# A change to a kernel

A Trainium2 kernel in raw Bass. Each change is traced through the code before it is run; then its result is given, and at the end why.

## The inputs

From the reference program:

~~~python
kernel_name = 'mk_adj_resnorm_d2_adj_r2_33b544'
_drawn_inputs = setup_inputs
def setup_inputs(seed: int=0):
    np.random.seed(seed)
    _w = jnp.asarray
    def _rec_inputs():
        import jax
        import jax.numpy as jnp
        _gk = jax.random.key(seed)
        x = -0.000929 + 1 * jax.random.normal(jax.random.fold_in(_gk, 1), (8192, 128), jnp.float32)
        _a = jax.random.bernoulli(jax.random.fold_in(_gk, 2), 0.000244141, (8192, 8192))
        _a = jnp.logical_or(_a, jnp.swapaxes(_a, -1, -2))
        _a = jnp.logical_or(_a, jnp.eye(8192, dtype=bool))
        _af = _a.astype(jnp.float32)
        _af = _af * jax.random.uniform(jax.random.fold_in(_gk, 3), (8192, 8192), jnp.float32, 0.05, 1)
        adj = _af
        return (x, adj)
    x, adj = _rec_inputs()
    def _L0_gnn_setup():
        import jax, jax.numpy as jnp
        import numpy as np
        N = 4096
        IN_DIM = 128
        OUT_DIM = 128
        key = jax.random.key(seed)
        k1, k2, k3, k4 = jax.random.split(key, 4)
        X = jax.random.normal(k1, (N, IN_DIM), dtype=jnp.float32)
        A = jax.random.uniform(k2, (N, N), dtype=jnp.float32)
        limit = float(np.sqrt(6.0 / (IN_DIM + OUT_DIM)))
        W = jax.random.uniform(k3, (OUT_DIM, IN_DIM), dtype=jnp.float32, minval=-limit, maxval=limit)
        b = jnp.zeros((OUT_DIM,), dtype=jnp.float32)
        return {'X': X, 'A': A, 'W': W, 'b': b}
    _L0_gnn_all = _L0_gnn_setup()
    _L0_gnn_in = {k: v for k, v in _L0_gnn_all.items() if k in ('W', 'b')}
    del _L0_gnn_all
    def _L1_gnn_setup():
        import jax, jax.numpy as jnp
        import numpy as np
        N = 8192
        F_IN = 128
        F_OUT = 128
        K = 3
        key = jax.random.key(seed)
        k1, k2, k3 = jax.random.split(key, 3)
        x = jax.random.normal(k1, (N, F_IN), dtype=jnp.float32)
        L_tilde = jax.random.normal(k2, (N, N), dtype=jnp.float32) / jnp.sqrt(jnp.float32(N))
        weight = jax.random.normal(k3, (K, F_IN, F_OUT), dtype=jnp.float32) * (1.0 / np.sqrt(F_IN))
        bias = jnp.zeros((F_OUT,), dtype=jnp.float32)
        return {'x': x, 'L_tilde': L_tilde, 'weight': weight, 'bias': bias}
    _L1_gnn_all = _L1_gnn_setup()
    _L1_gnn_in = {k: v for k, v in _L1_gnn_all.items() if k in ('weight', 'bias')}
    del _L1_gnn_all
    return {'x': x, 'adj': adj, 'L0_gnn_W': _L0_gnn_in['W'], 'L0_gnn_b': _L0_gnn_in['b'], 'L1_gnn_weight': _L1_gnn_in['weight'], 'L1_gnn_bias': _L1_gnn_in['bias']}
def setup_inputs(seed=0):
    import zlib
    import numpy as np
    out = dict(_drawn_inputs(seed))
    spreads = {'L0_gnn_b': (0.0, 0.1), 'L1_gnn_bias': (0.0, 0.335)}
    factors = {}
    for name, (base, spread) in spreads.items():
        noise = np.random.default_rng([zlib.crc32(name.encode()), seed]).standard_normal(out[name].shape)
        drawn = base * np.exp(spread * noise) if base else spread * noise
        out[name] = jnp.asarray(drawn.astype(out[name].dtype))
    for name, factor in factors.items():
        out[name] = (out[name] * factor).astype(out[name].dtype)
    return out
~~~

## The kernel

This version passes the check below. Parts that the changes do not touch are left out, as marked.

~~~python
from contextlib import ExitStack
import concourse.bass as bass
from concourse import mybir
ALU = mybir.AluOpType
ACT = mybir.ActivationFunctionType
AX_X = mybir.AxisListType.X
F32 = mybir.dt.float32
F32R = mybir.dt.float32r
BF16 = mybir.dt.bfloat16
P = 128
Q = 32
NQ = P // Q
BLK = 1024
HALF = 512
CH = BLK // P
COLS_Q = BLK // NQ
GR = HALF // Q
TILE = HALF * BLK // P
STRIPS = HALF // P
DMAS = 4
GC = 2
NG = CH // GC
GSZ = GC * HALF
LN_EPS = 1e-5
def tri(n):
    return n * (n + 1) // 2
def build(nc, x, adj, w0, b0, w1, b1, out):
    N, D = x.shape
    NB = N // BLK
    assert D == P and adj.shape[0] == N and NB >= 4
    WITH = tri(NB)
    STRICT = tri(NB - 1)
    def q_1(i, j): return tri(i - 2) + (i - 1) + j
    def q_2(r, m): return STRICT + tri(r) + m
    def q_3(i, j): return STRICT + WITH + tri(i) + j
    def q_4(r, m): return STRICT + 2 * WITH + tri(r) + m
    def load_2(r, m): return NB * NB + tri(r) + m
    def load_3(i, j): return NB * NB + WITH + tri(i) + j
    def load_4(r, m): return NB * NB + 2 * WITH + tri(r) + m
    def a_1(i, j): return q_1(i, j)
    def a_2(r, m): return STRICT + tri(r) + m
    def a_3(i, j): return STRICT + WITH + tri(i - 1) + j
    def a_4(r, m): return 2 * STRICT + WITH + tri(r) + m
    def b_2(r, m): return tri(r - 1) + m
    def b_3(i, j): return STRICT + tri(i) + j
    with ExitStack() as ctx:
        def sb(name, shape, dt=F32):
            return ctx.enter_context(nc.sbuf_tensor(name, shape, dt))
        def ps(name, shape):
            return ctx.enter_context(nc.psum_tensor(name, shape, F32))
        def sem(name):
            return ctx.enter_context(nc.semaphore(name))
        nat = [sb(f"nat{h}", [P, TILE]) for h in range(2)]
        at = [sb(f"at{k}", [P, GSZ]) for k in range(2)]
        high = [sb(f"high{g}", [P, GSZ], F32R) for g in range(NG)]
        low = [sb(f"low{g}", [P, GSZ], F32R) for g in range(NG)]
        dx_t = sb("dx_t", [P, NB * BLK])
        x1 = sb("x1", [P, NB * BLK])
        part = sb("part", [P, NB * BLK])
        wa_h = sb("wa_h", [P, BLK], F32R)
        wa_l = sb("wa_l", [P, BLK], F32R)
        wb_h = sb("wb_h", [P, BLK], F32R)
        wb_l = sb("wb_l", [P, BLK], F32R)
        xrow = sb("xrow", [P, BLK])
        trow = sb("trow", [P, BLK])
# ... lines 66 to 73 left out
        ones_r = sb("ones_r", [P, P], F32R)
# ... lines 75 to 88 left out
        acc_a = ps("acc_a", [P, 2, HALF])
        acc_b = ps("acc_b", [P, 2, HALF])
# ... lines 91 to 98 left out
        turned = sem("turned")
        high_set = sem("high_set")
        low_dve = sem("low_dve")
        low_pool = sem("low_pool")
        used = sem("used")
        wa_high = sem("wa_high")
        wa_low = sem("wa_low")
        wb_high = sem("wb_high")
        wb_low = sem("wb_low")
        a_taken = [sem(f"a_taken{h}") for h in range(2)]
        b_taken = [sem(f"b_taken{h}") for h in range(2)]
# ... lines 110 to 119 left out
        p0_set = sem("p0_set")
# ... lines 121 to 131 left out
        u_read = sem("u_read")
# ... lines 133 to 140 left out
        DVE_CONST = 4 + NQ + NQ + 2
        def alone(wait):
            wait.then_inc(own_wait, 1)
        def blockof(t, i):
            return t[:, bass.ds(i * BLK, BLK)]
        def halfof(t, i, h):
            return t[:, bass.ds(i * BLK + h * HALF, HALF)]
        def per_chunk(t):
            return t.rearrange("p (b d) -> p b d", b=CH)
        def over_features(t):
            return t.unsqueeze(2).broadcast_to([P, CH, D])
        def over_chunks(t):
            return t.unsqueeze(1).broadcast_to([P, CH, D])
        def packed(t, h):
            return t[:].rearrange("p (b a c) -> p a b c", b=CH, a=NQ)[:, 2 * h:2 * h + 2]
        def in_order(t):
            return t.rearrange("p (a b c) -> p a b c", a=2, b=CH)
        def node_rows(t, i, a):
            return t[bass.ds(i * BLK + a * COLS_Q, COLS_Q), :].rearrange("(b c) d -> c b d", c=Q)
        def wait(engine, semaphore, value):
            if not isinstance(value, int) or value > 0:
                engine.wait_ge(semaphore, value)
        block = ctx.enter_context(nc.Block())
        @block.sync
        def _(sp):
# ... lines 166 to 168 left out
            sp.dma_start(bias1[:], b1.partition_broadcast(P)).then_inc(const_in, 16)
            def free(h, blocks):
                if not isinstance(blocks, int) or blocks > 0:
                    alone(sp.wait_ge(nat_free[h], blocks))
            def square(i, j, blocks):
                for h in range(2):
                    free(h, blocks)
                    for a in range(NQ):
                        src = adj[bass.ds(i * BLK + h * HALF, HALF), bass.ds(j * BLK + a * COLS_Q, COLS_Q)]
                        dst = nat[h][Q * a:Q * a + Q, :].rearrange("r (g c) -> r g c", g=GR)
                        sp.dma_start(dst, src.rearrange("(g r) c -> r g c", r=Q)).then_inc(tile_in[h], 16)
            def strips(i, j, blocks):
                for h in range(2):
                    free(h, blocks)
                    for s in range(STRIPS):
                        src = adj[bass.ds(i * BLK + h * HALF + s * P, P), bass.ds(j * BLK, BLK)]
                        sp.dma_start(nat[h][:, s * BLK:(s + 1) * BLK], src).then_inc(tile_in[h], 16)
            strips(0, 0, 0)
            with sp.Fori(1, NB) as j:
# ... lines 188 to 203 left out
        def _(pool):
            nc.gpsimd.memset(ident[:], 0.0).then_inc(pool_const, 1)
            nc.gpsimd.memset(neg_half[:], -0.5).then_inc(pool_const, 1)
            pool.wait_ge(pool_const, 2)
            nc.gpsimd.affine_select(out=ident[:], in_=ident[:], compare_op=ALU.not_equal, fill=1.0, base=0,
                                    pattern=[[-1, P]], channel_multiplier=1).then_inc(pool_const, 1)
            def load_x(i):
                for a in range(NQ):
                    dst = xrow[Q * a:Q * a + Q, :].rearrange("c (b d) -> c b d", b=CH)
                    pool.dma_start(dst, node_rows(x, i, a)).then_inc(xrow_in, 16)
            def power(dst, src, signal):
                nc.gpsimd.tensor_tensor(dst[:], src[:], neg_half[:], ALU.pow).then_inc(signal, 1)
            def low_group(q, h, g):
                pool.wait_ge(high_set, 2 * NG * q + NG * h + g + 1)
                nc.gpsimd.tensor_tensor(low[g][:], at[g % 2][:], high[g][:].bitcast(F32), ALU.subtract).then_inc(low_pool, 1)
            def low_half(w_h, w_l, src, row, half, w_high, w_low, blocks):
                alone(pool.wait_ge(w_high, 2 * blocks + half + 1))
                part_ = slice(half * HALF, (half + 1) * HALF)
                nc.gpsimd.tensor_tensor(w_l[:, part_], halfof(src, row, half), w_h[:, part_].bitcast(F32),
                                        ALU.subtract).then_inc(w_low, 1)
            def low_block(q, row, a=None, b=None):
                for half in range(2):
                    low_group(q, 0, 2 * half + 1)
                    if a is not None:
                        low_half(wa_h, wa_l, dx_t, row, half, wa_high, wa_low, a)
                    if b is not None:
                        low_half(wb_h, wb_l, x1, row, half, wb_high, wb_low, b)
                low_group(q, 1, 1)
                low_group(q, 1, 3)
            load_x(0)
            pool.wait_ge(safe_set, 1)
            power(root, safe, root_set)
            pool.wait_ge(dx_set, 1)
            load_x(1)
            low_block(0, 0, a=0)
            pool.wait_ge(safe_set, 2)
            power(root, safe, root_set)
            with pool.Fori(2, NB) as i:
                alone(pool.wait_ge(dx_set, i))
                load_x(i)
                with pool.Fori(0, i) as j:
                    low_block(q_1(i, j), j, a=a_1(i, j))
                pool.wait_ge(safe_set, i + 1)
                power(root, safe, root_set)
            pool.wait_ge(dx_set, NB)
            load_x(NB - 1)
            low_block(q_2(0, 0), NB - 1, a=a_2(0, 0))
            pool.wait_ge(var_set, 1)
            power(rstd, var, rstd_set)
            pool.wait_ge(xrow_read, 1)
            load_x(NB - 2)
            low_block(q_2(1, 0), NB - 1, a=a_2(1, 0), b=b_2(1, 0))
            low_block(q_2(1, 1), NB - 2, a=a_2(1, 1))
            with pool.Fori(2, NB) as r:
                low_block(q_2(r, 0), NB - 1, a=a_2(r, 0), b=b_2(r, 0))
                pool.wait_ge(var_set, r)
                power(rstd, var, rstd_set)
                alone(pool.wait_ge(xrow_read, r))
                load_x(NB - 1 - r)
                with pool.Fori(1, r) as m:
                    low_block(q_2(r, m), NB - 1 - m, a=a_2(r, m), b=b_2(r, m))
                low_block(q_2(r, r), NB - 1 - r, a=a_2(r, r))
            pool.wait_ge(var_set, NB)
            power(rstd, var, rstd_set)
            low_block(q_3(0, 0), 0, b=b_3(0, 0))
# ... lines 269 to 274 left out
            def finish(r):
                pool.wait_ge(var_set, NB + r + 1)
                power(rstd, var, rstd_set)
                alone(pool.wait_ge(y_set, r + 1))
                for a in range(NQ):
                    src = z[Q * a:Q * a + Q, :].rearrange("c (b d) -> c b d", b=CH)
                    pool.dma_start(node_rows(out, NB - 1 - r, a), src).then_inc(y_out, 16)
            low_block(q_4(0, 0), NB - 1, a=a_4(0, 0))
            with pool.Fori(1, NB) as r:
# ... lines 284 to 287 left out
            finish(NB - 1)
            pool.wait_ge(y_out, 16 * NQ * NB)
        @block.scalar
        def _(act):
            def copy(dst, src):
                return nc.scalar.activation(dst, src, ACT.Copy)
            def high_group(q, h, g, first=False):
                act.wait_ge(turned, 2 * NG * q + NG * h + g + 1)
                if h == 1 or not first:
                    act.wait_ge(used, 2 * NG * q + NG * (h - 1) + g + 1)
                copy(high[g][:], at[g % 2][:]).then_inc(high_set, 1)
            def high_half(w_h, src, row, half, w_high, last):
                if last is not None:
                    act.wait_ge(used, 2 * NG * last + NG + 2 * half + 2)
                part_ = slice(half * HALF, (half + 1) * HALF)
                copy(w_h[:, part_], halfof(src, row, half)).then_inc(w_high, 1)
            def high_block(q, row, a=None, b=None, first=False, between=None):
                for half in range(2):
                    for g in (2 * half, 2 * half + 1):
                        high_group(q, 0, g, first)
                    if a is not None:
                        high_half(wa_h, dx_t, row, half, wa_high, a if a is not False else None)
                    if b is not None:
                        high_half(wb_h, x1, row, half, wb_high, b if b is not False else None)
                act.sem_inc(nat_free[0], 1)
                if between is not None:
                    between()
                for g in range(NG):
                    high_group(q, 1, g)
                act.sem_inc(nat_free[1], 1)
            ups = up_sum[:].rearrange("p (s j) -> p s j", j=NB)
            def strips(i, j):
                for h in range(2):
                    act.wait_ge(tile_in[h], 16 * DMAS * (NB * i + j + 1))
                    for s in range(STRIPS):
                        strip = nat[h][:, s * BLK:(s + 1) * BLK]
                        last = nc.scalar.activation(strip, strip, ACT.Copy,
                                                    accum_out=ups[:, STRIPS * h + s, bass.ds(j, 1)])
                    last.then_inc(nat_free[h], 1)
            def take_h(i, h):
                act.wait_ge(used, 2 * NG * q_1(i, i) - NG + NG * h)
                copy(halfof(part, i, h), acc_a[:, h]).then_inc(a_taken[h], 1)
            act.wait_ge(dve_const, DVE_CONST)
            with act.Fori(0, NB) as j:
                strips(0, j)
            def row_1(i, first):
                act.wait_ge(dx_set, i)
                copy(ups[:, :, bass.ds(i - 1, 1)], zero_s[:].unsqueeze(2)).then_inc(up_zeroed, 1)
                if first:
                    high_block(0, 0, a=False, first=True)
                else:
                    with act.Fori(0, i) as j:
                        high_block(q_1(i, j), j, a=q_1(i, j) - 1)
                take_h(i, 0)
                take_h(i, 1)
                with act.Fori(i, NB) as j:
                    strips(i, j)
            row_1(1, True)
            with act.Fori(2, NB) as i:
                row_1(i, False)
            def take_b(r):
                act.wait_ge(p0_set, 2 * r + 2)
                for h in range(2):
                    copy(halfof(part, NB - 1 - r, h), acc_b[:, h]).then_inc(b_taken[h], 1)
            act.wait_ge(dx_set, NB)
            high_block(q_2(0, 0), NB - 1, a=q_2(0, 0) - 1)
            act.wait_ge(x1_set, 1)
            high_block(q_2(1, 0), NB - 1, a=q_2(1, 0) - 1, b=False)
            high_block(q_2(1, 1), NB - 2, a=q_2(1, 1) - 1)
            with act.Fori(2, NB) as r:
                high_block(q_2(r, 0), NB - 1, a=q_2(r, 0) - 1, b=q_2(r, 0) - 2, between=lambda: take_b(r - 1))
                with act.Fori(1, r) as m:
                    act.wait_ge(x1_set, m + 1)
                    high_block(q_2(r, m), NB - 1 - m, a=q_2(r, m) - 1, b=q_2(r, m) - 1)
                high_block(q_2(r, r), NB - 1 - r, a=q_2(r, r) - 1)
            take_b(NB - 1)
            def take_t(i):
                act.wait_ge(t_ps, i + 1)
                copy(blockof(dx_t, i), s0[:]).then_inc(t_set, 1)
                act.wait_ge(t_set, i + 1)
            def take_u(i):
                act.wait_ge(p0_set, 2 * NB + 2 * i + 2)
                for h in range(2):
                    copy(halfof(part, i, h), acc_a[:, h]).then_inc(a_taken[h], 1)
            def take_both(i):
                take_u(i)
                take_t(i)
            act.wait_ge(x1_set, NB)
            high_block(q_3(0, 0), 0, b=q_3(0, 0) - 2)
            take_t(0)
            high_block(q_3(1, 0), 0, a=q_3(1, 0) - 2, b=q_3(1, 0) - 1)
            high_block(q_3(1, 1), 1, b=q_3(1, 1) - 1)
            with act.Fori(2, NB) as i:
                high_block(q_3(i, 0), 0, a=q_3(i, 0) - 2, b=q_3(i, 0) - 1, between=lambda: take_both(i - 1))
                with act.Fori(1, i) as j:
                    high_block(q_3(i, j), j, a=q_3(i, j) - 1, b=q_3(i, j) - 1)
                high_block(q_3(i, i), i, b=q_3(i, i) - 1)
            take_both(NB - 1)
            def stage_rows(r):
                if not isinstance(r, int):
                    act.wait_ge(out_ps, r)
                copy(xrow[:], blockof(x1, NB - 1 - r)).then_inc(rows_set, 1)
                copy(trow[:], blockof(dx_t, NB - 1 - r)).then_inc(rows_set, 1)
            def take_rows(r):
                act.wait_ge(rows_ps, 2 * r + 1)
                copy(xrow[:], s0[:]).then_inc(p12_set, 1)
                act.wait_ge(rows_ps, 2 * r + 2)
                copy(trow[:], s1[:]).then_inc(p12_set, 1)
            act.wait_ge(xrow_read, NB)
            high_block(q_4(0, 0), NB - 1, a=q_4(0, 0) - 2)
# ... lines 398 to 406 left out
        def _(dve):
            nc.vector.memset(zero_s[:], 0.0).then_inc(dve_const, 1)
            nc.vector.memset(zeros[:], 0.0).then_inc(dve_const, 1)
            nc.vector.memset(ones_r[:].bitcast(F32), 1.0).then_inc(dve_const, 1)
            nc.vector.memset(blockof(part, 0), 0.0).then_inc(dve_const, 1)
            for q in range(NQ):
                nc.vector.memset(same_q[q][:], 0.0).then_inc(dve_const, 1)
# ... lines 414 to 421 left out
            nc.vector.tensor_copy(w0t[:], s1[:, 0:D]).then_inc(dve_const, 1)
            def own_order(signal, start):
                count = [0]
                def step(ins):
                    count[0] += 1
                    ins.then_inc(signal, 1)
                    dve.wait_ge(signal, start + count[0])
                return step
            def turn(q, h, g, first=False):
                before = 2 * NG * q + NG * h + g - 2
                if not (first and h == 0 and g < 2):
                    dve.wait_ge(high_set, before + 1)
                    if g % 2:
                        dve.wait_ge(low_pool, NG * q + NG // 2 * h + g // 2)
                    else:
                        dve.wait_ge(low_dve, NG * q + NG // 2 * h + g // 2)
                src = nat[h][:].rearrange("p (g b c) -> p g b c", g=GR, b=CH)[:, :, GC * g:GC * (g + 1)]
                dst = at[g % 2][:].rearrange("p (b g r) -> p g b r", b=GC, g=GR)
                nc.vector.transpose(dst, src).then_inc(turned, 1)
            def low_group(q, h, g):
                dve.wait_ge(high_set, 2 * NG * q + NG * h + g + 1)
                nc.vector.tensor_tensor(low[g][:], at[g % 2][:], high[g][:].bitcast(F32), ALU.subtract).then_inc(low_dve, 1)
            def tile(q, h, blocks, first=False):
                dve.wait_ge(tile_in[h], 16 * DMAS * (blocks + 1))
                for g in range(0, NG, 2):
                    turn(q, h, g, first)
                    turn(q, h, g + 1, first)
                    low_group(q, h, g)
            def both(q, blocks, first=False):
                for h in range(2):
                    tile(q, h, blocks, first)
            STEPS1 = NQ + 3
            def row_1(i):
                step = own_order(steps1, STEPS1 * i)
                lower = not isinstance(i, int) or i > 0
                if lower:
                    for h in range(2):
                        dve.wait_ge(used, 2 * NG * q_1(i, i) - NG + NG * h)
                        if not isinstance(i, int):
                            dve.wait_ge(deg_ps, i)
                        nc.vector.tensor_copy(packed(p0, h), in_order(acc_b[:, h])).then_inc(low_taken, 1)
                for h in range(2):
                    dve.wait_ge(nat_free[h], NB * i + NB)
                if lower:
                    dve.wait_ge(up_zeroed, i)
                nc.vector.tensor_reduce(up1[:], ups, AX_X, ALU.add).then_inc(sums_set, 1)
                dve.wait_ge(deg_ps, i + 1)
                for a in range(NQ):
                    rows = slice(Q * a, Q * a + Q)
                    step(nc.vector.tensor_scalar(deg[rows, :], s1[rows, CH * a:CH * a + CH], 1.0, None, ALU.add))
                if lower:
                    step(nc.vector.tensor_tensor(deg[:], deg[:], s1[:, 2 * GR:2 * GR + CH], ALU.add))
                else:
                    step(nc.vector.tensor_scalar(deg[:], deg[:], 0.0, None, ALU.add))
                step(nc.vector.tensor_scalar(is0[:], deg[:], 0.0, None, ALU.is_equal))
                nc.vector.tensor_tensor(safe[:], deg[:], is0[:], ALU.add).then_inc(safe_set, 1)
                dve.wait_ge(safe_set, i + 1)
                step(nc.vector.tensor_scalar(is0[:], is0[:], -1.0, 1.0, ALU.mult, ALU.add))
                dve.wait_ge(root_set, i + 1)
                d_i = dcol[:, bass.ds(i * CH, CH)]
                nc.vector.tensor_tensor(d_i, root[:], is0[:], ALU.mult).then_inc(d_set, 1)
                dve.wait_ge(d_set, i + 1)
                dve.wait_ge(xrow_in, 16 * NQ * (i + 1))
                nc.vector.tensor_tensor(per_chunk(blockof(dx_t, i)), per_chunk(xrow[:]), over_features(d_i),
                                        ALU.mult).then_inc(dx_set, 1)
# ... lines 487 to 490 left out
            with dve.Fori(2, NB) as i:
                with dve.Fori(0, i) as j:
                    both(q_1(i, j), NB * i + j)
                row_1(i)
            def norm(step, rows, dst, signal, first=0):
                step(nc.vector.tensor_reduce(mean[:], per_chunk(z[:]), AX_X, ALU.add))
                step(nc.vector.tensor_scalar(mean[:], mean[:], 1.0 / D, None, ALU.mult))
                step(nc.vector.tensor_tensor(per_chunk(z[:]), per_chunk(z[:]), over_features(mean[:]), ALU.subtract))
                step(nc.vector.tensor_tensor(p0[:], z[:], z[:], ALU.mult))
                step(nc.vector.tensor_reduce(var[:], per_chunk(p0[:]), AX_X, ALU.add))
                nc.vector.tensor_scalar(var[:], var[:], 1.0 / D, LN_EPS, ALU.mult, ALU.add).then_inc(var_set, 1)
                dve.wait_ge(rstd_set, rows + 1)
                nc.vector.tensor_tensor(per_chunk(dst), per_chunk(z[:]), over_features(rstd[:]),
                                        ALU.mult).then_inc(signal, 1)
                alone(dve.wait_ge(signal, rows + 1 - first))
            STEPS2 = 6
            def h_half(r, h):
                alone(dve.wait_ge(used, 2 * NG * q_2(r, r) + NG + NG * h))
                nc.vector.tensor_tensor(packed(p0, h), in_order(acc_a[:, h]), in_order(halfof(part, NB - 1 - r, h)),
                                        ALU.add).then_inc(p0_set, 1)
            def norm_0(r):
                step = own_order(steps2, STEPS2 * r)
                i = NB - 1 - r
                dve.wait_ge(z_ps, r + 1)
                nc.vector.tensor_tensor(per_chunk(z[:]), per_chunk(s0[:]), over_features(dcol[:, bass.ds(i * CH, CH)]),
                                        ALU.mult).then_inc(s0_read, 1)
                dve.wait_ge(s0_read, r + 1)
                dve.wait_ge(xrow_in, 16 * NQ * (NB + r + 1))
                nc.vector.tensor_tensor(z[:], z[:], xrow[:], ALU.add).then_inc(xrow_read, 1)
                dve.wait_ge(xrow_read, r + 1)
                step(nc.vector.tensor_tensor(per_chunk(z[:]), per_chunk(z[:]), over_chunks(bias0[:]), ALU.add))
                norm(step, r, blockof(x1, i), x1_set)
            for h in range(2):
                dve.wait_ge(a_taken[h], NB - 1)
            both(q_2(0, 0), load_2(0, 0))
            h_half(0, 0)
            h_half(0, 1)
            dve.wait_ge(p0_set, 2)
            nc.vector.memset(blockof(part, NB - 1), 0.0).then_inc(part_zero, 1)
            norm_0(0)
            both(q_2(1, 0), load_2(1, 0))
# ... lines 532 to 543 left out
            def t_half(i, h):
                if not isinstance(i, int) or i > 0:
                    dve.wait_ge(t_ps, i)
                alone(dve.wait_ge(used, 2 * NG * q_3(i, i) + NG + NG * h))
                nc.vector.tensor_tensor(packed(p0, h), in_order(acc_b[:, h]), in_order(halfof(part, i, h)),
                                        ALU.add).then_inc(p0_set, 1)
            dve.wait_ge(part_zero, 1)
            for h in range(2):
                dve.wait_ge(b_taken[h], NB - 1)
            both(q_3(0, 0), load_3(0, 0))
            t_half(0, 0)
            t_half(0, 1)
            dve.wait_ge(p0_set, 2 * NB + 2)
            nc.vector.memset(blockof(part, 0), 0.0).then_inc(part_zero, 1)
            both(q_3(1, 0), load_3(1, 0))
            both(q_3(1, 1), load_3(1, 1))
# ... lines 560 to 569 left out
            def u_half(r, h):
                alone(dve.wait_ge(used, 2 * NG * q_4(r, r) + NG + NG * h))
                nc.vector.tensor_tensor(packed(p0, h), in_order(acc_a[:, h]), in_order(halfof(part, NB - 1 - r, h)),
                                        ALU.add).then_inc(u_read, 1)
            def t2(r):
                dve.wait_ge(u_read, 2 * r + 2)
                dve.wait_ge(p12_set, 2 * r + 1)
                nc.vector.scalar_tensor_tensor(out=p0[:], in0=p0[:], scalar=2.0, in1=xrow[:], op0=ALU.mult,
                                               op1=ALU.subtract).then_inc(t2_set, 1)
            def norm_1(r):
                step = own_order(steps4, STEPS4 * r)
                dve.wait_ge(out_ps, r + 1)
                if not isinstance(r, int) or r > 0:
                    dve.wait_ge(y_out, 16 * NQ * r)
                nc.vector.tensor_tensor(z[:], s0[:], blockof(x1, NB - 1 - r), ALU.add).then_inc(s0_read, 1)
                dve.wait_ge(s0_read, NB + r + 1)
                step(nc.vector.tensor_tensor(per_chunk(z[:]), per_chunk(z[:]), over_chunks(bias1[:]), ALU.add))
                norm(step, NB + r, z[:], y_set, NB)
            dve.wait_ge(t_ps, NB)
            dve.wait_ge(part_zero, 2)
            for h in range(2):
                dve.wait_ge(a_taken[h], 2 * NB - 2)
            both(q_4(0, 0), load_4(0, 0))
            def row_4(r):
                u_half(r - 1, 0)
                tile(q_4(r, 0), 0, load_4(r, 0))
                u_half(r - 1, 1)
                t2(r - 1)
                tile(q_4(r, 0), 1, load_4(r, 0))
                norm_1(r - 1)
                with dve.Fori(1, r + 1) as m:
                    both(q_4(r, m), load_4(r, m))
# ... lines 602 to 609 left out
        def _(pe):
            def chunk(t, b):
                return t[:, b * P:(b + 1) * P]
            def clear(acc, h):
                for b in range(HALF // P):
                    pe.matmul(acc[:, h, b * P:(b + 1) * P], zeros[:], zeros[:], start=(b == 0), stop=False,
                              skip_group_check=True)
            def add(to, w, m, stop=False):
                return pe.matmul(to, w, m, start=False, stop=stop, skip_group_check=True)
            def tile(q, h, a=None, b=None, sums=False, diagonal=False):
                for g in range(NG):
                    pe.wait_ge(high_set, 2 * NG * q + NG * h + g + 1)
                    pe.wait_ge(low_pool if g % 2 else low_dve, NG * q + NG // 2 * h + g // 2 + 1)
                    for acc, w_h, w_l, w_low, blocks in ((acc_b, wb_h, wb_l, wb_low, b), (acc_a, wa_h, wa_l, wa_low, a)):
                        if blocks is None:
                            continue
                        if h == 0 and g % 2 == 0:
                            pe.wait_ge(w_low, 2 * blocks + g // 2 + 1)
                        for c in range(GC):
                            ch = GC * g + c
                            cols = slice(c * HALF, (c + 1) * HALF)
                            if diagonal:
                                to = acc[:, h].rearrange("p (a b c) -> p a b c", a=2, b=CH)[:, :, ch]
                                eye = ident_r[:, 2 * Q * h:2 * Q * (h + 1)].rearrange("p (a c) -> p a c", a=2)
                                add(to, chunk(w_h, ch), eye)
                                add(to, chunk(w_l, ch), eye)
                            add(acc[:, h], chunk(w_h, ch), high[g][:, cols])
                            add(acc[:, h], chunk(w_l, ch), high[g][:, cols])
                            last = add(acc[:, h], chunk(w_h, ch), low[g][:, cols], stop=True)
                    if sums:
                        for c in range(GC):
                            cols = slice(c * HALF, (c + 1) * HALF)
                            add(acc_b[:, h], ones_r[:], high[g][:, cols])
                            last = add(acc_b[:, h], ones_r[:], low[g][:, cols], stop=True)
                    last.then_inc(used, 1)
            pe.wait_ge(const_in, 16 * 4)
            pe.wait_ge(pool_const, 3)
            pe.transpose(s1[:, 0:D], z[:, 0:D], ident[:]).then_inc(w0_turned, 1)
            pe.wait_ge(dve_const, DVE_CONST)
            def degrees(i):
                pe.wait_ge(sums_set, i + 1)
                for q in range(NQ):
                    to = s1[:, 0:2 * GR].rearrange("p (s q) -> p q s", q=NQ)[:, q]
                    mm = pe.matmul(to, same_q[q][:], up1[:], start=(q == 0), stop=(q == NQ - 1), skip_group_check=True)
                if not isinstance(i, int) or i > 0:
                    pe.wait_ge(low_taken, 2 * i)
                    for b in range(CH):
                        mm = add(s1[:, 2 * GR + b:2 * GR + b + 1], chunk(p0, b), ident[:, 0:1], stop=True)
                mm.then_inc(deg_ps, 1)
# ... lines 659 to 664 left out
            with pe.Fori(2, NB) as i:
                for h in range(2):
                    pe.wait_ge(a_taken[h], i - 1)
                    clear(acc_a, h)
                    pe.wait_ge(low_taken, 2 * i - 2)
# ... lines 670 to 674 left out
                degrees(i)
            def z_row(r):
                pe.wait_ge(p0_set, 2 * r + 2)
                if not isinstance(r, int) or r > 0:
                    pe.wait_ge(s0_read, r)
                for b in range(CH):
                    mm = pe.matmul(chunk(s0, b), chunk(p0, b), w0t[:], start=True, stop=True, skip_group_check=True)
                mm.then_inc(z_ps, 1)
            for h in range(2):
                pe.wait_ge(a_taken[h], NB - 1)
                clear(acc_a, h)
                tile(q_2(0, 0), h, a=a_2(0, 0), diagonal=True)
            z_row(0)
            for h in range(2):
                clear(acc_a, h)
                pe.wait_ge(low_taken, 2 * NB - 2)
                clear(acc_b, h)
                tile(q_2(1, 0), h, a=a_2(1, 0), b=b_2(1, 0))
            for h in range(2):
                tile(q_2(1, 1), h, a=a_2(1, 1), diagonal=True)
            with pe.Fori(2, NB) as r:
                z_row(r - 1)
                for h in range(2):
                    clear(acc_a, h)
                    pe.wait_ge(b_taken[h], r - 1)
                    clear(acc_b, h)
                    tile(q_2(r, 0), h, a=a_2(r, 0), b=b_2(r, 0))
                with pe.Fori(1, r) as m:
                    for h in range(2):
                        tile(q_2(r, m), h, a=a_2(r, m), b=b_2(r, m))
                for h in range(2):
                    tile(q_2(r, r), h, a=a_2(r, r), diagonal=True)
            z_row(NB - 1)
            def t_row(i):
                pe.wait_ge(p0_set, 2 * NB + 2 * i + 2)
                if isinstance(i, int) and i == 0:
                    pe.wait_ge(s0_read, NB)
                else:
                    pe.wait_ge(t_set, i)
                for b in range(CH):
                    mm = pe.transpose(chunk(s0, b), chunk(p0, b), ident[:])
                mm.then_inc(t_ps, 1)
            for h in range(2):
                pe.wait_ge(b_taken[h], NB - 1)
                clear(acc_b, h)
                tile(q_3(0, 0), h, b=b_3(0, 0))
            t_row(0)
            for h in range(2):
                clear(acc_b, h)
                clear(acc_a, h)
                tile(q_3(1, 0), h, a=a_3(1, 0), b=b_3(1, 0))
            for h in range(2):
                tile(q_3(1, 1), h, b=b_3(1, 1))
            with pe.Fori(2, NB) as i:
                t_row(i - 1)
                for h in range(2):
                    clear(acc_b, h)
                    pe.wait_ge(a_taken[h], NB - 1 + i - 1)
                    clear(acc_a, h)
                    tile(q_3(i, 0), h, a=a_3(i, 0), b=b_3(i, 0))
                with pe.Fori(1, i) as j:
                    for h in range(2):
                        tile(q_3(i, j), h, a=a_3(i, j), b=b_3(i, j))
                for h in range(2):
                    tile(q_3(i, i), h, b=b_3(i, i))
            t_row(NB - 1)
            def rows_back(r):
                pe.wait_ge(s0_read, NB + r)
                pe.wait_ge(rows_set, 2 * r + 2)
                for b in range(CH):
                    mm = pe.transpose(chunk(s0, b), chunk(xrow, b), ident[:])
                mm.then_inc(rows_ps, 1)
                for b in range(CH):
                    mm = pe.transpose(chunk(s1, b), chunk(trow, b), ident[:])
                mm.then_inc(rows_ps, 1)
            def out_row(r):
                pe.wait_ge(p12_set, 2 * r + 2)
                pe.wait_ge(t2_set, r + 1)
                for b in range(CH):
                    for n, src in enumerate((xrow, trow, p0)):
                        mm = pe.matmul(chunk(s0, b), chunk(src, b), cheb[:, n * D:(n + 1) * D], start=(n == 0),
                                       stop=(n == 2), skip_group_check=True)
                mm.then_inc(out_ps, 1)
            for h in range(2):
                pe.wait_ge(a_taken[h], 2 * NB - 2)
                clear(acc_a, h)
                tile(q_4(0, 0), h, a=a_4(0, 0))
            pe.wait_ge(t_set, NB)
            rows_back(0)
            with pe.Fori(1, NB) as r:
                out_row(r - 1)
                for h in range(2):
                    clear(acc_a, h)
                    tile(q_4(r, 0), h, a=a_4(r, 0))
                rows_back(r)
                with pe.Fori(1, r + 1) as m:
                    for h in range(2):
                        tile(q_4(r, m), h, a=a_4(r, m))
            out_row(NB - 1)
_INPUTS = ["x", "adj", "L0_gnn_W", "L0_gnn_b", "L1_gnn_weight", "L1_gnn_bias"]
def kernel(**inputs):
    import numpy as np
    import concourse.bacc as bacc
    from concourse.bass_utils import run_bass_kernel_spmd
    nc = bacc.Bacc("TRN2", target_bir_lowering=False, num_devices=1)
    arrays, args = {}, []
    for name in _INPUTS:
        a = np.ascontiguousarray(inputs[name])
        arrays[f"in_{name}"] = a
        args.append(nc.dram_tensor(f"in_{name}", a.shape, mybir.dt.from_np(a.dtype), kind="ExternalInput").ap())
    out = nc.dram_tensor("out_rows", arrays["in_x"].shape, F32, kind="ExternalOutput").ap()
# ... lines 786 to 788 left out
~~~

## The check

Each version is built for the chip and then run in the instruction-level simulator with its race detector on. The run must end, and the outputs must be finite and agree with the reference within bounds. A version can fail by a data race, a semaphore race, a deadlock, NaN or inf, wrong values, a read of memory that it has not written, or a refusal by the build. The simulator fills memory that was never written with NaN and refuses most reads of bytes that still belong to an earlier tile.

## Change 1, to the kernel above

~~~diff
--- before.py
+++ after.py
@@ -51,9 +51,9 @@
         def sem(name):
             return ctx.enter_context(nc.semaphore(name))
         nat = [sb(f"nat{h}", [P, TILE]) for h in range(2)]
-        at = [sb(f"at{k}", [P, GSZ]) for k in range(2)]
+        at = [sb(f"at{g}", [P, GSZ]) for g in range(NG)]
         high = [sb(f"high{g}", [P, GSZ], F32R) for g in range(NG)]
-        low = [sb(f"low{g}", [P, GSZ], F32R) for g in range(NG)]
+        low = [sb(f"low{k}", [P, GSZ], F32R) for k in range(2)]
         dx_t = sb("dx_t", [P, NB * BLK])
         x1 = sb("x1", [P, NB * BLK])
         part = sb("part", [P, NB * BLK])
@@ -213,17 +213,19 @@
                     pool.dma_start(dst, node_rows(x, i, a)).then_inc(xrow_in, 16)
             def power(dst, src, signal):
                 nc.gpsimd.tensor_tensor(dst[:], src[:], neg_half[:], ALU.pow).then_inc(signal, 1)
-            def low_group(q, h, g):
+            def low_group(q, h, g, first=False):
                 pool.wait_ge(high_set, 2 * NG * q + NG * h + g + 1)
-                nc.gpsimd.tensor_tensor(low[g][:], at[g % 2][:], high[g][:].bitcast(F32), ALU.subtract).then_inc(low_pool, 1)
+                if not (first and h == 0 and g < 2):
+                    pool.wait_ge(used, 2 * NG * q + NG * h + g - 1)
+                nc.gpsimd.tensor_tensor(low[g % 2][:], at[g][:], high[g][:].bitcast(F32), ALU.subtract).then_inc(low_pool, 1)
             def low_half(w_h, w_l, src, row, half, w_high, w_low, blocks):
                 alone(pool.wait_ge(w_high, 2 * blocks + half + 1))
                 part_ = slice(half * HALF, (half + 1) * HALF)
                 nc.gpsimd.tensor_tensor(w_l[:, part_], halfof(src, row, half), w_h[:, part_].bitcast(F32),
                                         ALU.subtract).then_inc(w_low, 1)
-            def low_block(q, row, a=None, b=None):
+            def low_block(q, row, a=None, b=None, first=False):
                 for half in range(2):
-                    low_group(q, 0, 2 * half + 1)
+                    low_group(q, 0, 2 * half + 1, first)
                     if a is not None:
                         low_half(wa_h, wa_l, dx_t, row, half, wa_high, wa_low, a)
                     if b is not None:
@@ -235,7 +237,7 @@
             power(root, safe, root_set)
             pool.wait_ge(dx_set, 1)
             load_x(1)
-            low_block(0, 0, a=0)
+            low_block(0, 0, a=0, first=True)
             pool.wait_ge(safe_set, 2)
             power(root, safe, root_set)
             with pool.Fori(2, NB) as i:
@@ -295,7 +297,7 @@
                 act.wait_ge(turned, 2 * NG * q + NG * h + g + 1)
                 if h == 1 or not first:
                     act.wait_ge(used, 2 * NG * q + NG * (h - 1) + g + 1)
-                copy(high[g][:], at[g % 2][:]).then_inc(high_set, 1)
+                copy(high[g][:], at[g][:]).then_inc(high_set, 1)
             def high_half(w_h, src, row, half, w_high, last):
                 if last is not None:
                     act.wait_ge(used, 2 * NG * last + NG + 2 * half + 2)
@@ -428,25 +430,25 @@
                     dve.wait_ge(signal, start + count[0])
                 return step
             def turn(q, h, g, first=False):
-                before = 2 * NG * q + NG * h + g - 2
+                if h == 1 or not first:
+                    if g % 2:
+                        dve.wait_ge(low_pool, NG * q + NG // 2 * (h - 1) + g // 2 + 1)
+                    else:
+                        dve.wait_ge(low_dve, NG * q + NG // 2 * (h - 1) + g // 2 + 1)
+                src = nat[h][:].rearrange("p (g b c) -> p g b c", g=GR, b=CH)[:, :, GC * g:GC * (g + 1)]
+                dst = at[g][:].rearrange("p (b g r) -> p g b r", b=GC, g=GR)
+                nc.vector.transpose(dst, src).then_inc(turned, 1)
+            def low_group(q, h, g, first=False):
+                dve.wait_ge(high_set, 2 * NG * q + NG * h + g + 1)
                 if not (first and h == 0 and g < 2):
-                    dve.wait_ge(high_set, before + 1)
-                    if g % 2:
-                        dve.wait_ge(low_pool, NG * q + NG // 2 * h + g // 2)
-                    else:
-                        dve.wait_ge(low_dve, NG * q + NG // 2 * h + g // 2)
-                src = nat[h][:].rearrange("p (g b c) -> p g b c", g=GR, b=CH)[:, :, GC * g:GC * (g + 1)]
-                dst = at[g % 2][:].rearrange("p (b g r) -> p g b r", b=GC, g=GR)
-                nc.vector.transpose(dst, src).then_inc(turned, 1)
-            def low_group(q, h, g):
-                dve.wait_ge(high_set, 2 * NG * q + NG * h + g + 1)
-                nc.vector.tensor_tensor(low[g][:], at[g % 2][:], high[g][:].bitcast(F32), ALU.subtract).then_inc(low_dve, 1)
+                    dve.wait_ge(used, 2 * NG * q + NG * h + g - 1)
+                nc.vector.tensor_tensor(low[g % 2][:], at[g][:], high[g][:].bitcast(F32), ALU.subtract).then_inc(low_dve, 1)
             def tile(q, h, blocks, first=False):
                 dve.wait_ge(tile_in[h], 16 * DMAS * (blocks + 1))
                 for g in range(0, NG, 2):
                     turn(q, h, g, first)
                     turn(q, h, g + 1, first)
-                    low_group(q, h, g)
+                    low_group(q, h, g, first)
             def both(q, blocks, first=False):
                 for h in range(2):
                     tile(q, h, blocks, first)
@@ -619,10 +621,9 @@
             def tile(q, h, a=None, b=None, sums=False, diagonal=False):
                 for g in range(NG):
                     pe.wait_ge(high_set, 2 * NG * q + NG * h + g + 1)
-                    pe.wait_ge(low_pool if g % 2 else low_dve, NG * q + NG // 2 * h + g // 2 + 1)
-                    for acc, w_h, w_l, w_low, blocks in ((acc_b, wb_h, wb_l, wb_low, b), (acc_a, wa_h, wa_l, wa_low, a)):
-                        if blocks is None:
-                            continue
+                    products = [(acc_b, wb_h, wb_l, wb_low, b), (acc_a, wa_h, wa_l, wa_low, a)]
+                    products = [p for p in products if p[-1] is not None]
+                    for acc, w_h, w_l, w_low, blocks in products:
                         if h == 0 and g % 2 == 0:
                             pe.wait_ge(w_low, 2 * blocks + g // 2 + 1)
                         for c in range(GC):
@@ -635,12 +636,16 @@
                                 add(to, chunk(w_l, ch), eye)
                             add(acc[:, h], chunk(w_h, ch), high[g][:, cols])
                             add(acc[:, h], chunk(w_l, ch), high[g][:, cols])
-                            last = add(acc[:, h], chunk(w_h, ch), low[g][:, cols], stop=True)
                     if sums:
                         for c in range(GC):
-                            cols = slice(c * HALF, (c + 1) * HALF)
-                            add(acc_b[:, h], ones_r[:], high[g][:, cols])
-                            last = add(acc_b[:, h], ones_r[:], low[g][:, cols], stop=True)
+                            add(acc_b[:, h], ones_r[:], high[g][:, c * HALF:(c + 1) * HALF])
+                    pe.wait_ge(low_pool if g % 2 else low_dve, NG * q + NG // 2 * h + g // 2 + 1)
+                    for c in range(GC):
+                        cols = slice(c * HALF, (c + 1) * HALF)
+                        for acc, w_h, w_l, w_low, blocks in products:
+                            last = add(acc[:, h], chunk(w_h, GC * g + c), low[g % 2][:, cols], stop=True)
+                        if sums:
+                            last = add(acc_b[:, h], ones_r[:], low[g % 2][:, cols], stop=True)
                     last.then_inc(used, 1)
             pe.wait_ge(const_in, 16 * 4)
             pe.wait_ge(pool_const, 3)
~~~

### Trace

1. The hunks in order.
   - Allocation: `at` goes from 2 to NG = 4 tiles of [P, 1024] F32, and `low` from 4 to 2.
   - Pool `low_group`: reads `at[g]`, writes `low[g % 2]`, gains a wait on `used` and a `first` flag. `low_block` passes the flag, and `low_block(0, 0, a=0, first=True)` sets it.
   - ACT `high_group`: reads `at[g]`.
   - DVE `turn`: writes `at[g]`. Its `high_set` wait is gone, and its `low_pool`/`low_dve` thresholds move back one tile. DVE `low_group`: writes `low[g % 2]`, with a new wait on `used`.
   - PE `tile`: a product list; all `high` products of a group come first, then the wait on `low_pool`/`low_dve`, then the `low` products, then `used`.

2. Space. Two F32 tiles of 4 KiB per partition are added and two F32R tiles of the same size are removed, so the sum is unchanged. `low` keeps its F32R dtype and `at` keeps F32, so each operand keeps its kind.

3. Does `turn` overwrite `at[g]` too early? NG = 4, so one q holds 8 groups and each low engine makes 4 per q. For q = 5, h = 0, g = 1 the wait is `low_pool` >= 20 - 2 + 0 + 1 = 19. The Pool low of (4, 1, 1) has index 16 + 2 + 0 = 18, so its completion makes 19. That low waited on `high_set` for its own group, so the ACT copy out of `at[1]` had also completed. The removed `high_set` wait is therefore covered through the low count. For h = 1, g = 2, q = 0 the wait is `low_dve` >= 0 + 0 + 1 + 1 = 2, the second even group of half 0. With `first` and h = 0 nothing has been written before. The exact match holds.

4. Does a low group overwrite `low[g % 2]` while PE reads it? The previous reader is group g - 2 in the flat order. Flat index is 8q + 4h + g, so group g - 2 has completed at `used` >= 8q + 4h + g - 1, and that is the new wait. At q = 0, h = 0, g = 2 it is 1. At g = 3 it is 2. At q = 1, h = 0, g = 0 it is 7, which is group (0, 1, 2). `used` is attached to the last matmul of each group, after the `low` products; by the Trainium skill's TensorE page matmuls complete in program order, so the count covers every read of the group. Memory order is sound.

5. PE reads. `low[g % 2]` is read after `low_pool` or `low_dve` >= 4q + 2h + g//2 + 1, the producing group. `high[g]` is read after `high_set`. `w_h` and `w_l` are still guarded by `w_low` at h = 0, g even, and the low products use `chunk(w_h, GC * g + c)`, the same chunk as before. The sum terms are all the same, only reordered. `last` is assigned in every case where a product exists.

6. The new waits on `used` make DVE and Pool wait for PE inside a tile: `low_group(q, h, 2)` on DVE needs PE to have finished group 0 of that same tile. Before, DVE could finish a whole tile with no such dependence on the same tile. Each place where PE needs something from DVE before a tile has to be checked against DVE's order.

7. Pool within a block. `low_group(q, 0, 1)`, then `low_half` 0, then `low_group(q, 0, 3)` with `used` >= 8q + 2. Of Pool's work, PE's groups 0 and 1 need the low of group 1 and `w_low` at 2·blocks + 1, which is `low_half` 0, both already issued. PE group 2 needs `low_half` 1, issued after group 3's low, which awaits group 1 only. On ACT, `high_half` 0 follows groups 0 and 1, and its own `used` wait names an older block. No cycle arises here.

8. First phase. For row i PE runs its tiles and then `degrees(i)`; DVE runs `both` for the row and then `row_1(i)`. The clears wait for `low_taken` of 2i - 2, given by DVE in the previous `row_1`. DVE gives these before entering the next row's tiles, so nothing points backwards. Lines 487 to 490 and 670 to 674 are left out.

9. Second and third phases. For r = 0, DVE issues `h_half(0, 0)`, `h_half(0, 1)` and `norm_0(0)` ahead of `both(q_2(1, 0), ...)`, and PE's `z_row(0)` precedes its tile q_2(1, 0); consistent. The same holds for `t_half(0, *)` and `t_row(0)`. The later rows on DVE are in lines 532 to 543 and 560 to 569, left out, so whether a half is taken between two tiles there stays open.

10. Fourth phase, fully printed on both engines. DVE, `row_4(r)`:
    `u_half(r - 1, 0)`
    `tile(q_4(r, 0), 0, load_4(r, 0))`
    `u_half(r - 1, 1)`
    `t2(r - 1)`
    PE, for r from 1: `out_row(r - 1)`, then `clear(acc_a, h)` and `tile(q_4(r, 0), h, ...)`. In `out_row`: `pe.wait_ge(t2_set, r + 1)`.

11. Run r = 1 with q = q_4(1, 0). `u_half(0, 0)` waits for `used` of q_4(0, 0), half 0, and proceeds. In the tile, `turn` 0 and 1 wait for lows of the previous tile, which arrive. `low_group(q, 0, 0)` waits for `used` >= 8q - 1, group 2 of the previous tile; it passes, since PE finishes q_4(0, 0) before `out_row(0)`. `turn` 2 and 3 pass on lows of the previous tile. Then `low_group(q, 0, 2)` waits for `used` >= 8q + 1, which is group 0 of tile q, half 0.

12. Where is PE? It has finished q_4(0, 0), so `used` is 8q, and `rows_back(0)` is done. It enters `out_row(0)` and waits for `t2_set` >= 1. The only increment of `t2_set` in the printed code is in `t2`, which `row_4` issues as `t2(r - 1)` after the tile of step 11. DVE waits at 8q + 1 and PE at `t2_set` 1.

13. Can anything else lift either wait? `used` is incremented only by PE's `tile`, and PE's next tile stands behind `out_row(0)`. Both engines take their waits in program order; the pull-ahead that the Trainium skill's TensorE page describes concerns weight loads, and does not carry a matmul past a wait. Pool also blocks in `low_group(q, 0, 3)` at `used` >= 8q + 2. In the version before, `low_group` on DVE had no `used` wait, and `turn` needed only ACT copies and lows; the ACT copies wait for the previous tile's `used`. So the tile could finish and `t2` followed.

14. Does an unseen line alter this? The call of `row_4` is in lines 602 to 609, but the order inside it is printed, and a last-row tail cannot move `t2(0)` ahead of the tile. If the unseen second or third phase interleaves its halves in the same way, the stop merely comes sooner: ACT's `between=lambda: take_b(r - 1)`, placed after half 0, would fit that pattern.

15. Weighing. Buffers, counts and operands hold, and no race or wrong sum was found. The cycle of steps 11 and 12 is met on every schedule: DVE waits for PE's first group of q_4(1, 0), and PE waits for `t2(0)` behind that same DVE tile. The forecast is a deadlock, at the fourth phase at the latest.

Verdict before the run: it deadlocks (chance of passing: 3 in 100).

### Result

The version deadlocked.

~~~text
DeadlockException: Deadlock detected!
simulate(): machine quiescent with 7 timeline(s) still parked — deadlock:
  Core 0: DVE waits for PE, PE waits for DVE.
  The program has branches, so an instruction said to be still to come may never run.
  Core 0: DVE is stuck at I-3162 (TensorTensor, kernel.py:445): used (Sem112) is 248 and must be >= 249. PE I-4880 (Matmult, kernel.py:620) would add 1, but comes 32 instructions after I-4819, where PE is stuck; 95 more instructions would add to it.
  Core 0: PE is stuck at I-4819 (EventSemaphore, just before kernel.py:686): p0_set (Sem131) is 3 and must be >= 4. DVE I-3113 (TensorTensor, kernel.py:511) adds 1 on each pass of its loop, and DVE is stuck in that loop at I-3162; 9 more instructions would add to it.
  Core 0: SP is stuck at I-337 (EventSemaphore, just before kernel.py:179): nat_free1 (Sem107) is 67 and must be >= 68. ACT I-1912 (EventSemaphore, just after kernel.py:295) would add 1, but comes 17 instructions after I-1875, where ACT is stuck; 11 more instructions would add to it.
  Core 0: ACT is stuck at I-1875 (RegisterMove, just before kernel.py:295): p0_set (Sem131) is 3 and must be >= 4. DVE I-3113 (TensorTensor, kernel.py:511) adds 1 on each pass of its loop, and DVE is stuck in that loop at I-3162; 9 more instructions would add to it.
  Core 0: PL is stuck at I-783 (TensorTensor, kernel.py:220): used (Sem112) is 248 and must be >= 250. PE I-4880 (Matmult, kernel.py:620) would add 1, but comes 32 instructions after I-4819, where PE is stuck; 95 more instructions would add to it.
~~~

## Trying a fix

Step 14 foresaw this second-phase form of steps 11 and 12: `used` 248 below 249 holds DVE's low group 2, and `p0_set` 3 below 4 holds PE in `z_row(1)`. PE's inputs must precede that low wait, in all three phases with such rows.

~~~diff
--- before.py
+++ after.py
@@ -444,9 +444,11 @@
                     dve.wait_ge(used, 2 * NG * q + NG * h + g - 1)
                 nc.vector.tensor_tensor(low[g % 2][:], at[g][:], high[g][:].bitcast(F32), ALU.subtract).then_inc(low_dve, 1)
-            def tile(q, h, blocks, first=False):
+            def tile(q, h, blocks, first=False, before_low=None):
                 dve.wait_ge(tile_in[h], 16 * DMAS * (blocks + 1))
                 for g in range(0, NG, 2):
                     turn(q, h, g, first)
                     turn(q, h, g + 1, first)
+                    if g == 2 and before_low is not None:
+                        before_low()
                     low_group(q, h, g, first)
             def both(q, blocks, first=False):
@@ -507,8 +509,11 @@
                 alone(dve.wait_ge(signal, rows + 1 - first))
             STEPS2 = 6
-            def h_half(r, h):
-                alone(dve.wait_ge(used, 2 * NG * q_2(r, r) + NG + NG * h))
-                nc.vector.tensor_tensor(packed(p0, h), in_order(acc_a[:, h]), in_order(halfof(part, NB - 1 - r, h)),
-                                        ALU.add).then_inc(p0_set, 1)
+            def h_half(r, first_half):
+                if first_half != 0:
+                    return
+                for h in range(2):
+                    alone(dve.wait_ge(used, 2 * NG * q_2(r, r) + NG + NG * h))
+                    nc.vector.tensor_tensor(packed(p0, h), in_order(acc_a[:, h]), in_order(halfof(part, NB - 1 - r, h)),
+                                            ALU.add).then_inc(p0_set, 1)
             def norm_0(r):
                 step = own_order(steps2, STEPS2 * r)
@@ -544,10 +549,13 @@
             h_half(NB - 1, 1)
             norm_0(NB - 1)
-            def t_half(i, h):
+            def t_half(i, first_half):
+                if first_half != 0:
+                    return
                 if not isinstance(i, int) or i > 0:
                     dve.wait_ge(t_ps, i)
-                alone(dve.wait_ge(used, 2 * NG * q_3(i, i) + NG + NG * h))
-                nc.vector.tensor_tensor(packed(p0, h), in_order(acc_b[:, h]), in_order(halfof(part, i, h)),
-                                        ALU.add).then_inc(p0_set, 1)
+                for h in range(2):
+                    alone(dve.wait_ge(used, 2 * NG * q_3(i, i) + NG + NG * h))
+                    nc.vector.tensor_tensor(packed(p0, h), in_order(acc_b[:, h]), in_order(halfof(part, i, h)),
+                                            ALU.add).then_inc(p0_set, 1)
             dve.wait_ge(part_zero, 1)
             for h in range(2):
@@ -595,7 +603,8 @@
             def row_4(r):
                 u_half(r - 1, 0)
-                tile(q_4(r, 0), 0, load_4(r, 0))
-                u_half(r - 1, 1)
-                t2(r - 1)
+                def finish_p0():
+                    u_half(r - 1, 1)
+                    t2(r - 1)
+                tile(q_4(r, 0), 0, load_4(r, 0), before_low=finish_p0)
                 tile(q_4(r, 0), 1, load_4(r, 0))
                 norm_1(r - 1)
~~~

The first `h_half` or `t_half` call now gives both `p0_set` counts; ACT takes both halves after all four turns, which releases PE's clears. In phase four `t2` follows those turns but precedes low group 2. Counts and buffers are unchanged. The risk is in the unseen rows: the halves are likely called 0 then 1, and ACT's unseen order in phase four could hide another cycle. Chance of passing: 85 in 100.

The patched version passed the check.

The run shows that no phase of the patched version deadlocks and that the left-out calls suit the patch; it was not run on a chip. The patch cures the fault and keeps four `at` and two `low` tiles. It gives up an overlap: DVE now waits for both accumulator halves of the previous row before the next tile's first `turn` in phase two, and in phase three if its left-out lines place the first call in the same way. The later `h_half` and `t_half` calls are empty. No hunk was tested alone.

## Why change 1 failed

The deciding rule is that each engine takes its semaphore waits in program order, which follows from the code. A `used` wait inside a DVE tile may only name a PE group that PE can reach without DVE work placed after that wait. Before the change four `low` tiles and no such wait let DVE finish half 0 without any PE group of that half. The Trainium skill's page on hangs lists unsatisfiable semaphore waits, so a chip would hang too (not run).

The trace in hindsight. Steps 6 and 11 to 13 decided it: a `used` wait inside a DVE tile, against a PE row step that needs DVE's work after that tile.

Step 15, "is met on every schedule": the run stopped in the second phase at `q_2(2, 0)` = 31, on `z_row(1)` and `p0_set`, so `out_row(0)` and `t2_set` were never reached. Step 14 had allowed for an earlier stop.

Step 1, "thresholds move back one tile": they drop by one count, from 4q + 2h + g // 2 to one less; a half tile has two counts per engine.

Step 9's open doubt over the left-out DVE rows is settled for the second phase: one half had been taken before the stuck tile and the other had not. This is read from `p0_set` at 3; the lines themselves are left out, and no message shows the order in the third phase. Step 12 also left out PE's `p12_set` wait, served by left-out lines. Step 10, "fully printed on both engines", goes too far: the calls of `row_4` on DVE are in left-out lines 602 to 609, as step 14 says. The fourth-phase cycle itself was never run; the patched version passed with that order changed too.

To carry over. When a change gives a producer fewer buffers and so a new wait on its consumer inside a tile, list what the consumer must get from that producer, directly or through another engine, before it can finish the group that the wait names, and see whether the producer's program order puts that work after the new wait.
